# A change to a kernel

A Trainium2 kernel in raw Bass. Each change is traced through the code before it is run; then its result is given, and at the end why.

## The inputs

From the reference program:

~~~python
kernel_name = 'mk_vit_tower_d1_tok_img1024_r4_0bef9e'
~~~

The reference program's inputs, by name, type and shape:

~~~text
x: float32 [4, 512, 256, 4]
L0_tok_weight: float32 [256, 4]
L0_tok_weighted_sum: float32 [256, 256]
L0_attn_W_in: float32 [256, 1024]
L0_attn_conv_w: float32 [512, 1, 4]
L0_attn_conv_b: float32 [512]
L0_attn_W_x: float32 [512, 96]
L0_attn_W_dt: float32 [64, 512]
L0_attn_b_dt: float32 [512]
L0_attn_A_log: float32 [512, 16]
L0_attn_Dp: float32 [512]
L0_attn_W_out: float32 [512, 256]
L0_ffn_W_router: float32 [256, 4]
L0_ffn_W1: float32 [4, 256, 1024]
L0_ffn_b1: float32 [4, 1024]
L0_ffn_Wo: float32 [1024, 256]
L0_ffn_bo: float32 [256]
L0_ffn_ln_gamma: float32 [256]
L0_ffn_ln_beta: float32 [256]
~~~

## The kernel

This version passes the check below. Parts that the changes do not touch are left out, as marked.

~~~python
import concourse.bass as bass
from concourse import mybir
from contextlib import ExitStack
P = 128
BATCH, SEQ = 4, 512
IN, TAPD, D = 256, 4, 256
KT = IN * TAPD // P
DC = D // P
LAYERS = 4
STEPS = LAYERS * BATCH
INNER, STATE, CONV, RANK = 512, 16, 4, 64
NI = INNER // P
TC = SEQ // P
EXPERTS, FF = 4, 1024
FC = FF // P
XPROJ = RANK + 2 * STATE
GROUP = 2
NG = STATE // GROUP
HALF = NI // 2
RING = 6
LAG = 2
DUB = 3
POOL_B = (6, 7, 10, 12)
ACT_B = tuple(s for s in range(STATE) if s not in POOL_B)
def build(nc, x_t, ws_t, w_t, w_in, conv_w, conv_b, w_x, w_dt, b_dt, a_log, d_skip, w_out,
          w_router, w1, b1, wo, bo, gamma, beta, out):
    f32 = mybir.dt.float32
    ALU = mybir.AluOpType
    ACT = mybir.ActivationFunctionType
    h_dram = nc.dram_tensor("h_dram", (BATCH, P, DC, SEQ), f32, kind="Internal").ap()
    x_dram = nc.dram_tensor("x_dram", (STEPS + BATCH, P, DC, SEQ), f32, kind="Internal").ap()
    bc_dram = nc.dram_tensor("bc_dram", (STEPS, 2 * STATE, SEQ), f32, kind="Internal").ap()
    ctx = ExitStack()
    with ctx:
        def sem(name):
            return ctx.enter_context(nc.semaphore(name))
        def tensors(stack):
            def sb(name, shape):
                return stack.enter_context(nc.sbuf_tensor(name, shape, f32))
            def pb(name, shape):
                return stack.enter_context(nc.psum_tensor(name, shape, f32))
            return sb, pb
        sb, _ = tensors(ctx)
        ident = sb("ident", [P, P])
        ones = sb("ones", [P, P])
        mean_w = sb("mean_w", [P, P])
        w_in_sb = sb("w_in_sb", [P, DC, 2 * INNER])
        w_x_sb = sb("w_x_sb", [P, NI, XPROJ])
        w_dt_sb = sb("w_dt_sb", [RANK, INNER])
        w_out_sb = sb("w_out_sb", [P, NI, D])
        conv_w_sb = sb("conv_w_sb", [P, NI, CONV])
        vec_sb = sb("vec_sb", [P, 3, NI])
        neg_a = sb("neg_a", [P, NI, STATE])
        ident_ready = sem("ident_ready")
        ones_ready = sem("ones_ready")
        weights_in = sem("weights_in")
        wout_in = sem("wout_in")
        x_stored = sem("x_stored")
        h_stored = sem("h_stored")
        mam = ExitStack()
        with mam:
            sb, pb = tensors(mam)
            xt = sb("xt", [P, DC, SEQ])
            xn = sb("xn", [P, DC, SEQ])
            norm = sb("norm", [P, TC])
            half_power = sb("half_power", [P, TC])
            diag_skip = sb("diag_skip", [P, NI, P])
            u = sb("u", [P, 2, NI, SEQ])
            delta = sb("delta", [P, 2, NI, SEQ])
            du = sb("du", [P, NI, SEQ])
            du_t = sb("du_t", [P, 2, TC, INNER])
            gate_t = sb("gate_t", [P, 2, TC, INNER])
            dbl = sb("dbl", [XPROJ, SEQ])
            b_t = sb("b_t", [P, 2, TC, STATE])
            dub_t = sb("dub_t", [P, DUB, TC, INNER])
            hid = sb("hid", [P, RING, NI, SEQ])
            tok_norm = sb("tok_norm", [P, TC])
            c_rep = sb("c_rep", [P, 2, GROUP, SEQ])
            yg_t = sb("yg_t", [P, NI, TC, P])
            y_d = sb("y_d", [P, NI, SEQ])
            x_out = sb("x_out", [P, DC, SEQ])
            y_all = pb("y_all", [P, NI, SEQ])
            y_ps = [y_all[:, d, :] for d in range(NI)]
            b_ps = [pb(f"b_ps{d}", [P, SEQ]) for d in range(2)]
            bank_a = pb("bank_a", [P, SEQ])
            bank_b = pb("bank_b", [P, SEQ])
            ws = dub_t[:, 0, :, :].rearrange("p a b -> p (a b)").rearrange("p (k o) -> p k o", k=KT)
            wc = dub_t[:, 1, :, :].rearrange("p a b -> p (a b)").rearrange("p (k o) -> p k o", k=KT)
# ... lines 89 to 106 left out
            f_hbb = [dub_t[:, 2, DC * (b % 2):DC * (b % 2) + DC, :] for b in range(BATCH)]
            f_rows = [(dbl if b % 2 == 0 else w_dt_sb)[0:EXPERTS, :] for b in range(BATCH)]
            f_sq = yg_t[:, 0:DC, :, :].rearrange("p a b c -> p a (b c)")
            f_tsq = yg_t[:, DC:2 * DC, :, :].rearrange("p a b c -> p a (b c)")
# ... lines 111 to 115 left out
            def zm(b, e):
                if b % 2:
                    return dub_t[:, e // 2, DC * (e % 2):DC * (e % 2) + DC, :]
                if e < 2:
                    return w_in_sb[:, e, :].rearrange("p (c s) -> p c s", c=DC)
                return u[:, 1, DC * (e - 2):DC * (e - 2) + DC, :]
            def inter(c):
                return hid[:, c // NI, c % NI, :]
# ... lines 124 to 126 left out
            tok_done = sem("tok_done")
            h_ready = sem("h_ready")
            mean_done = sem("mean_done")
            xc_ready = sem("xc_ready")
            sq_ready = sem("sq_ready")
            var_done = sem("var_done")
            ve_ready = sem("ve_ready")
            tok_root_ready = sem("tok_root_ready")
            spread_done = sem("spread_done")
            xo_ready = sem("xo_ready")
            setup = sem("setup")
            half_ready = sem("half_ready")
            a_exp = sem("a_exp")
            x_loaded = sem("x_loaded")
            msq_ready = sem("msq_ready")
            ss_done = sem("ss_done")
            ss_ready = sem("ss_ready")
            norm_ready = sem("norm_ready")
            rs_done = sem("rs_done")
            xn_ready = sem("xn_ready")
            x_done = sem("x_done")
            conv = [sem(f"conv{m}") for m in range(NI)]
            r_done = [sem(f"r_done{tc}") for tc in range(TC)]
            gate_ready = sem("gate_ready")
            u_ready = sem("u_ready")
            wx_done = sem("wx_done")
            dbl_ready = sem("dbl_ready")
            bc_stored = sem("bc_stored")
            c_in = [sem("c_in0"), sem("c_in1")]
            bt_done = sem("bt_done")
# ... lines 157 to 208 left out
            PICKS = 9
            def live(k):
                return 0 <= k < STEPS
            def inner(k):
                return 0 <= k < STEPS - 1
            with nc.Block() as block:
                @block.sync
                def _(sp):
# ... lines 217 to 219 left out
                    def load_tok(b):
                        if b >= 2:
                            sp.wait_ge(tok_done, DC * (b - 1))
                        sp.dma_start(hid[:, 2 * (b % 2):2 * (b % 2) + 2, :, :], x_t[b].rearrange("p (r d) s -> p r d s", r=2))\
                            .then_inc(xT_in[b % 2], 16)
                    def store_h(b):
                        sp.wait_ge(h_ready, b + 1)
                        sp.dma_start(h_dram[b], h_tok[b % 2]).then_inc(h_stored, 16)
                    def store_tok(b):
                        sp.wait_ge(xo_ready, b + 1)
                        sp.dma_start(x_dram[b], x_tok[b % 2]).then_inc(x_stored, 16)
                    load_tok(0)
                    load_tok(1)
                    sp.dma_start(w_in_sb[:, :, :], w_in.rearrange("(c p) n -> p c n", p=P)).then_inc(weights_in, 16)
                    sp.dma_start(w_x_sb[:, :, :], w_x.rearrange("(c p) n -> p c n", p=P)).then_inc(weights_in, 16)
                    sp.dma_start(w_dt_sb[:, :], w_dt).then_inc(weights_in, 16)
                    sp.dma_start(neg_a[:, :, :], a_log.rearrange("(c p) n -> p c n", p=P)).then_inc(weights_in, 16)
                    sp.dma_start(vec_sb[:, 0, :], conv_b).then_inc(weights_in, 16)
                    sp.dma_start(vec_sb[:, 1, :], b_dt).then_inc(weights_in, 16)
                    sp.dma_start(vec_sb[:, 2, :], d_skip).then_inc(weights_in, 16)
                    sp.dma_start(conv_w_sb[:, :, :], conv_w.rearrange("(c p) a n -> p c (a n)", p=P)).then_inc(weights_in, 16)
                    store_h(0)
                    load_tok(2)
                    sp.dma_start(w_out_sb[:, :, :], w_out.rearrange("(c p) n -> p c n", p=P)).then_inc(wout_in, 16)
                    load_tok(3)
                    store_h(1)
                    store_tok(1)
                    def load_x(k):
                        sp.wait_ge(xn_ready, k)
                        sp.wait_ge(x_stored, 16 * max(k, BATCH - 1) if k > 1 else 16)
                        sp.dma_start(xt[:, :, :], x_dram[k]).then_inc(x_loaded, 16)
                    def store_bc(k):
                        sp.wait_ge(dbl_ready, k + 1)
                        sp.dma_start(bc_dram[k], dbl[RANK:, :]).then_inc(bc_stored, 16)
                    def load_c(k, g):
                        n = NG * k + g
                        if g == 0:
                            sp.wait_ge(bc_stored, 16 * (k + 1))
                        if n >= 2:
                            sp.wait_ge(hc_ready, 2 * GROUP * (n - 1))
                        sp.dma_start(c_rep[:, n % 2, :, :],
                                     bc_dram[k, STATE + g * GROUP:STATE + (g + 1) * GROUP].partition_broadcast(P))\
                            .then_inc(c_in[n % 2], 16)
                    def store_x(k):
                        sp.wait_ge(x_out_ready, DC * (k + 1))
                        sp.dma_start(x_dram[k + BATCH], x_out[:, :, :]).then_inc(x_stored, 16)
# ... lines 266 to 269 left out
                    def load_w1(e):
                        if e == 0:
                            sp.wait_ge(skip_done, NI * (STEPS - 1))
                            sp.wait_ge(dut_done, TC * STEPS)
                            sp.wait_ge(decay_ready, NI * STATE * (STEPS - 1))
                            sp.wait_ge(b_ready, NI * STATE * (STEPS - 1))
                        sp.dma_start(w1_sb[e].rearrange("p (c x) s -> p c x s", c=DC),
                                     w1[e].rearrange("(c p) (x s) -> p c x s", p=P, x=2)).then_inc(w1_in, 16)
                    def load_wo():
                        sp.wait_ge(gated, NI * (STEPS - 1))
                        sp.dma_start(wo_sb.rearrange("p a (b o) -> p a b o", b=2),
                                     wo.rearrange("(a b p) o -> p a b o", p=P, b=2)).then_inc(w1_in, 16)
# ... lines 282 to 294 left out
                    def store_out(b):
                        sp.wait_ge(res_ready, b + 1)
                        sp.dma_start(out[b], f_res).then_inc(res_stored, 16)
# ... lines 298 to 329 left out
                    for b in range(1, BATCH):
                        store_out(b)
                    sp.wait_ge(res_stored, 16 * BATCH)
                @block.gpsimd
                def _(pool):
                    nc.gpsimd.memset(ident[:, :], 0.0).then_inc(ident_ready, 1)
                    pool.wait_ge(ident_ready, 1)
                    nc.gpsimd.affine_select(out=ident[:, :], in_=ident[:, :], compare_op=ALU.not_equal,
                                            fill=1.0, base=0, pattern=[[-1, P]], channel_multiplier=1)\
                        .then_inc(ident_ready, 1)
                    nc.gpsimd.memset(ones[:, :], 1.0).then_inc(ones_ready, 1)
                    nc.gpsimd.memset(mean_w[:, :], 1.0 / D).then_inc(ones_ready, 1)
                    nc.gpsimd.memset(half_power[:, :], -0.5).then_inc(half_ready, 1)
                    pool.wait_ge(half_ready, 1)
                    def tok_root(b):
                        pool.wait_ge(ve_ready, b + 1)
                        nc.gpsimd.tensor_tensor(tok_norm[:, :], tok_norm[:, :], half_power[:, :], ALU.pow)\
                            .then_inc(tok_root_ready, 1)
                    def root(k):
                        pool.wait_ge(ss_ready, k + 1)
                        nc.gpsimd.tensor_tensor(norm[:, :], norm[:, :], half_power[:, :], ALU.pow).then_inc(norm_ready, 1)
                    def times_u(k, half):
                        pool.wait_ge(delta_ready, NI * k + HALF * (half + 1))
                        if k:
                            pool.wait_ge(dut_done, TC * k)
                        rows = slice(half * HALF, (half + 1) * HALF)
                        nc.gpsimd.tensor_tensor(du[:, rows, :], delta[:, k % 2, rows, :], u[:, k % 2, rows, :],
                                                ALU.mult).then_inc(du_ready, 1)
                    def times_b(k, s):
                        i = STATE * k + s
                        if s == POOL_B[0]:
                            pool.wait_ge(du_t_ready, TC * (k + 1))
                            pool.wait_ge(b_t_ready, k + 1)
                        pool.wait_ge(b_ready, NI * (i - DUB + 1))
                        for tc in range(TC):
                            nc.gpsimd.tensor_scalar(dub_t[:, i % DUB, tc, :], du_t[:, k % 2, tc, :],
                                                    b_t[:, k % 2, tc, s:s + 1], 1.0, ALU.mult, ALU.mult).then_inc(dub_pool, 1)
                    def times_c(k, s, half):
                        n = NG * k + s // GROUP
                        if half == 0 and s % GROUP == 0:
                            pool.wait_ge(c_in[n % 2], 16 * (n // 2 + 1))
                        pool.wait_ge(scanned, NI * (STATE * k + s) + HALF * (half + 1))
                        part = hid[:, (STATE * k + s) % RING, half * HALF:(half + 1) * HALF, :]
                        nc.gpsimd.tensor_tensor(part, part, c_rep[:, n % 2, s % GROUP, :].unsqueeze(1)
                                                .broadcast_to([P, HALF, SEQ]), ALU.mult).then_inc(hc_ready, 1)
                    def head_root(b):
                        pool.wait_ge(f_ve_ready, b + 1)
                        nc.gpsimd.tensor_tensor(f_norm[:, 0, :], f_norm[:, 0, :], half_power[:, :], ALU.pow).then_inc(f_root_ready, 1)
                    def tail_root(b):
                        pool.wait_ge(t_ve_ready, b + 1)
                        nc.gpsimd.tensor_tensor(f_norm[:, 1, :], f_norm[:, 1, :], half_power[:, :], ALU.pow).then_inc(t_root_ready, 1)
                    def bias_beta(b):
                        pool.wait_ge(h2_ready, b + 1)
                        if b == 0:
                            pool.wait_ge(summed, NI * STEPS * STATE)
                        if b >= 2:
                            pool.wait_ge(res_ready, b - 1)
                        for m in range(DC):
                            last = nc.gpsimd.tensor_scalar(f_hbb[b][:, m, :], f_hb[b][:, m, :], fvec[:, 2, m:m + 1], 1.0, ALU.add, ALU.mult)
                        last.then_inc(hbb_ready, 1)
                    TOK_ROOT_AT = {(-2, 15): 1, (-1, 8): 2, (-1, 13): 3}
# ... lines 391 to 416 left out
                def _(act):
                    def h_copy(b):
                        act.wait_ge(tok_done, DC * (b + 1))
                        if b >= 2:
                            act.wait_ge(h_stored, 16 * (b - 1))
                            act.wait_ge(xc_ready, b - 1)
                        nc.scalar.activation(h_tok[b % 2], y_all[:, DC * (b % 2):DC * (b % 2) + DC, :], ACT.Copy).then_inc(h_ready, 1)
                    def tok_square(b):
                        act.wait_ge(xc_ready, b + 1)
                        if b:
                            act.wait_ge(var_done, b)
                        nc.scalar.activation(sq_tok, xc_tok, ACT.Square).then_inc(sq_ready, 1)
                    H_COPY_AT = {(-2, 9): 1, (-1, 5): 2, (-1, 10): 3}
                    TOK_SQUARE_AT = {(-2, 13): 1, (-1, 7): 2, (-1, 12): 3}
                    h_copy(0)
                    tok_square(0)
                    act.wait_ge(weights_in, 8 * 16)
                    nc.scalar.activation(neg_a[:, :, :], neg_a[:, :, :], ACT.Exp).then_inc(a_exp, 1)
                    def square(k):
                        if k:
                            act.wait_ge(x_loaded, 16 * k)
                        else:
                            act.wait_ge(xo_ready, 1)
                        if k:
                            for tc in range(TC):
                                act.wait_ge(r_done[tc], k)
                        nc.scalar.activation(xn[:, :, :], xt[:, :, :], ACT.Square).then_inc(msq_ready, 1)
                    def silu(k, m):
                        act.wait_ge(conv[m], CONV * (k + 1))
                        nc.scalar.activation(u[:, k % 2, m, :], u[:, k % 2, m, :], ACT.Silu).then_inc(u_ready, 1)
                    def gate(k, tc):
                        act.wait_ge(r_done[tc], k + 1)
                        if k >= 2:
                            act.wait_ge(gated, NI * (k - 1))
                        nc.scalar.activation(gate_t[:, k % 2, tc, :], (bank_a if tc % 2 == 0 else bank_b)[:, :], ACT.Silu)\
                            .then_inc(gate_ready, 1)
                    def dbl_copy(k):
                        act.wait_ge(wx_done, k + 1)
                        if k:
                            act.wait_ge(bc_stored, 16 * k)
                        nc.scalar.activation(dbl[:, :], bank_a[0:XPROJ, :], ACT.Copy).then_inc(dbl_ready, 1)
                    def softplus(k, d):
                        act.wait_ge(wdt_done, NI * k + d + 1)
                        nc.scalar.activation(delta[:, k % 2, d, :], (bank_a if d % 2 == 0 else bank_b)[:, :], ACT.Softplus,
                                             bias=vec_sb[:, 1, d:d + 1]).then_inc(delta_ready, 1)
                    def du_copy(k, tc):
                        act.wait_ge(dut_done, TC * k + tc + 1)
                        nc.scalar.activation(du_t[:, k % 2, tc, :], bank_a[:, :], ACT.Copy).then_inc(du_t_ready, 1)
                    def y_copy(k, dc):
                        act.wait_ge(back_done, NI * k + dc + 1)
                        nc.scalar.activation(y_d[:, dc, :], (bank_b if dc < 2 else bank_a)[:, :], ACT.Copy).then_inc(y_ready, 1)
                    def x_copy(k, m):
                        act.wait_ge(wout_done, DC * k + m + 1)
                        if m == 0:
                            act.wait_ge(x_stored, 16 * (k + BATCH - 1))
                        nc.scalar.activation(x_out[:, m, :], bank_a[:, :], ACT.Copy).then_inc(x_out_ready, 1)
                    def decay(k, s):
                        i = STATE * k + s
# ... lines 475 to 496 left out
                    def head_square(b):
                        act.wait_ge(z_centered, b + 1)
                        if b:
                            act.wait_ge(f_var_done, b)
                        if b == 1:
                            act.wait_ge(back_done, NI * STEPS)
                        nc.scalar.activation(f_sq if b else zm(0, 0), f_z[b], ACT.Square).then_inc(f_sq_ready, 1)
                    def rows_copy(b):
                        act.wait_ge(rows_done, b + 1)
                        nc.scalar.activation(f_rows[b], bank_b[0:EXPERTS, :], ACT.Copy).then_inc(rows_ready, 1)
                    def tail_square(b):
                        act.wait_ge(y_centered, b + 1)
                        if b:
                            act.wait_ge(t_var_done, b)
                        nc.scalar.activation(f_tsq, f_y, ACT.Square).then_inc(t_sq_ready, 1)
                    def gelu(b, c):
                        act.wait_ge(work_done, FC * b + c + 1)
                        if b and c == 0:
                            act.wait_ge(out_done, b)
                        nc.scalar.activation(inter(c), work_ps[c % 4], ACT.Gelu).then_inc(gelu_ready, 1)
                    def last_y_copy(dc):
                        act.wait_ge(back_done, NI * (STEPS - 1) + dc + 1)
                        nc.scalar.activation(y_d[:, dc, :], y_ps[DC + dc % 2], ACT.Copy).then_inc(y_ready, 1)
                    def last_x_copy(m):
                        act.wait_ge(wout_done, DC * (STEPS - 1) + m + 1)
                        if m == 0:
                            act.wait_ge(x_stored, 16 * (STEPS + BATCH - 2))
                        nc.scalar.activation(x_out[:, m, :], y_ps[DC + m], ACT.Copy).then_inc(x_out_ready, 1)
                    act.wait_ge(setup, 6)
                    for k in range(-2, STEPS):
# ... lines 527 to 596 left out
                    tail_square(BATCH - 1)
                @block.vector
                def _(dve):
                    def center(b):
                        dve.wait_ge(mean_done, b + 1)
                        if b:
                            dve.wait_ge(xo_ready, b)
                        nc.vector.tensor_tensor(xc_tok, h_tok[b % 2], mean_ps[:, :].unsqueeze(1).broadcast_to([P, DC, SEQ]),
                                                ALU.subtract).then_inc(xc_ready, 1)
                    def variance(b):
                        dve.wait_ge(var_done, b + 1)
                        nc.vector.tensor_scalar(tok_norm[:, :], var_ps[:, 0:TC], 1e-5, None, ALU.add).then_inc(ve_ready, 1)
                    def tok_scale(b):
                        dve.wait_ge(spread_done, b + 1)
                        if b == 3:
                            dve.wait_ge(x_stored, 16)
                        nc.vector.tensor_tensor(x_tok[b % 2] if b else xt[:, :, :], xc_tok,
                                                var_ps[:, :].unsqueeze(1).broadcast_to([P, DC, SEQ]), ALU.mult).then_inc(xo_ready, 1)
                    CENTER_AT = {(-2, 11): 1, (-1, 6): 2, (-1, 11): 3}
                    VARIANCE_AT = {(-2, 15): 1, (-1, 8): 2, (-1, 13): 3}
                    TOK_SCALE_AT = {(-1, 1): 1, (-1, 10): 2, (-1, 15): 3}
                    dve.wait_ge(tw_in, 2 * TAPD * 16)
                    nc.vector.tensor_tensor(wc, ws, wd.unsqueeze(1).broadcast_to([P, KT, D]), ALU.mult).then_inc(wc_ready, 1)
                    center(0)
                    variance(0)
                    tok_scale(0)
                    dve.wait_ge(a_exp, 1)
                    nc.vector.tensor_scalar(neg_a[:, :, :], neg_a[:, :, :], -1.0, None, ALU.mult).then_inc(setup, 1)
                    dve.wait_ge(ident_ready, 2)
                    for d in range(NI):
                        nc.vector.tensor_scalar(diag_skip[:, d, :], ident[:, :], vec_sb[:, 2, d:d + 1], None, ALU.mult)\
                            .then_inc(setup, 1)
                    nc.vector.memset(yg_t[:, 0, 0, 0:1], 0.0).then_inc(setup, 1)
                    def mean_square(k):
                        dve.wait_ge(ss_done, k + 1)
                        if k:
                            dve.wait_ge(rs_done, k)
                        nc.vector.tensor_scalar(norm[:, :], bank_a[:, 0:TC], 1e-24, 1.0 / D,
                                                ALU.max, ALU.mult).then_inc(ss_ready, 1)
                    def normalize(k):
                        dve.wait_ge(rs_done, k + 1)
                        if k:
                            dve.wait_ge(x_loaded, 16 * k)
                        nc.vector.tensor_tensor(xn[:, :, :], xt[:, :, :], bank_b[:, :].unsqueeze(1).broadcast_to([P, DC, SEQ]),
                                                ALU.mult).then_inc(xn_ready, 1)
                    def tap(k, m, t):
                        if t == 0:
                            dve.wait_ge(x_done, NI * k + m + 1)
                            if k >= 2:
                                dve.wait_ge(skip_done, NI * (k - 2) + m + 1)
                            nc.vector.tensor_scalar(u[:, k % 2, m, :], bank_b[:, :], conv_w_sb[:, m, CONV - 1:CONV],
                                                    vec_sb[:, 0, m:m + 1], ALU.mult, ALU.add).then_inc(conv[m], 1)
                        else:
                            w = CONV - 1 - t
                            dve.wait_ge(conv[m], CONV * k + t)
                            nc.vector.scalar_tensor_tensor(u[:, k % 2, m, t:], bank_b[:, 0:SEQ - t], conv_w_sb[:, m, w:w + 1],
                                                           u[:, k % 2, m, t:], ALU.mult, ALU.add).then_inc(conv[m], 1)
                    def b_copy(k):
                        dve.wait_ge(bt_done, k + 1)
                        nc.vector.tensor_copy(b_t[:, k % 2, :, :], bank_b[:, 0:TC * STATE]
                                              .rearrange("p (a b) -> p a b", a=TC)).then_inc(b_t_ready, 1)
                    def gating(k, dc):
                        dve.wait_ge(summed, NI * (STATE * (k + 1) - 1) + dc + 1)
                        dve.wait_ge(gate_ready, TC * (k + 1))
                        if k:
                            dve.wait_ge(back_done, NI * (k - 1) + dc + 1)
                        nc.vector.tensor_tensor(yg_t[:, dc, :, :], y_ps[dc][:, :].rearrange("p (a b) -> p a b", a=TC),
                                                gate_t[:, k % 2, :, dc * P:(dc + 1) * P], ALU.mult).then_inc(gated, 1)
                    TAP_AT = {(9, 2): (0, 0), (9, 3): (0, 1), (10, 0): (0, 2), (10, 1): (0, 3),
# ... lines 666 to 668 left out
                    LATE_TAP_AT = {(0, 0): (3, 2), (0, 1): (3, 3)}
                    MASK_AT = {(13, 1): 0, (14, 0): 1, (14, 3): 2, (15, 1): 3}
                    GATING_AT = {(1, 1): 0, (1, 2): 1, (1, 3): 2, (2, 0): 3}
                    tt = nc.vector.tensor_tensor
                    wide = [P, DC, SEQ]
                    def residual(b):
                        dve.wait_ge(hx_in[b], 32)
                        tt(f_hb[b], f_hb[b], f_xb[b], ALU.add).then_inc(h2_ready, 1)
                    def head_center(b):
                        dve.wait_ge(f_mean_done, b + 1)
                        if b == 3:
                            dve.wait_ge(fy_ready, 1)
                        tt(f_z[b], f_hb[b], (bank_a if b else bank_b)[:, :].unsqueeze(1).broadcast_to(wide), ALU.subtract)\
                            .then_inc(z_centered, 1)
                    def head_variance(b):
                        dve.wait_ge(f_var_done, b + 1)
                        nc.vector.tensor_scalar(f_norm[:, 0, :], bank_b[:, 0:TC], 1e-5, None, ALU.add).then_inc(f_ve_ready, 1)
                    def head_scale(b):
                        dve.wait_ge(f_spread_done, b + 1)
                        tt(f_z[b], f_z[b], bank_b[:, :].unsqueeze(1).broadcast_to(wide), ALU.mult).then_inc(z_ready, 1)
                    def choose(b):
                        def step(n):
                            dve.wait_ge(pick, PICKS * b + n)
                        dve.wait_ge(logits_done, b + 1)
                        if b:
                            dve.wait_ge(zm_ready, EXPERTS * b)
                        nc.vector.tensor_copy(logit[:, :, :], bank_b[:, 0:TC * EXPERTS].rearrange("p (t e) -> p t e", t=TC)).then_inc(pick, 1)
                        step(1)
                        tt(top[:, :, :], logit[:, :, 0:2], logit[:, :, 2:4], ALU.max).then_inc(pick, 1)
# ... lines 698 to 701 left out
                        step(4)
                        nc.vector.tensor_scalar(left[:, :], chosen[:, :, 0], -1.0, 1.0, ALU.mult, ALU.add).then_inc(pick, 1)
                        step(5)
                        tt(chosen[:, :, 1:3], chosen[:, :, 1:3], left[:, :].unsqueeze(2).broadcast_to([P, TC, 2]), ALU.mult).then_inc(pick, 1)
                        step(6)
                        nc.vector.scalar_tensor_tensor(chosen[:, :, 2], chosen[:, :, 1], 0.5, chosen[:, :, 2], ALU.is_lt, ALU.mult).then_inc(pick, 1)
                        tt(best[:, :], left[:, :], chosen[:, :, 1], ALU.subtract).then_inc(pick, 1)
                        step(8)
# ... lines 710 to 720 left out
                    def tail_y(b):
                        dve.wait_ge(out_done, b + 1)
                        if b:
                            dve.wait_ge(res_ready, b)
                        for m in range(DC):
                            ins = nc.vector.scalar_tensor_tensor(f_y[:, m, :], out_ps[:, m, :], fvec[:, 0, m:m + 1], f_z[b][:, m, :],
                                                                 ALU.add, ALU.add)
                        ins.then_inc(fy_ready, 1)
                    def tail_center(b):
                        dve.wait_ge(t_mean_done, b + 1)
                        tt(f_y, f_y, bank_a[:, :].unsqueeze(1).broadcast_to(wide), ALU.subtract).then_inc(y_centered, 1)
                    def tail_variance(b):
                        dve.wait_ge(t_var_done, b + 1)
                        nc.vector.tensor_scalar(f_norm[:, 1, :], bank_a[:, 0:TC], 1e-12, None, ALU.add).then_inc(t_ve_ready, 1)
                    def tail_scale(b):
                        dve.wait_ge(t_spread_done, b + 1)
                        tt(f_y, f_y, bank_a[:, :].unsqueeze(1).broadcast_to(wide), ALU.mult).then_inc(y_scaled, 1)
                    def finish(b):
                        dve.wait_ge(y_scaled, b + 1)
                        dve.wait_ge(hbb_ready, b + 1)
                        if b:
                            dve.wait_ge(res_stored, 16 * b)
                        for m in range(DC):
                            ins = nc.vector.scalar_tensor_tensor(f_res[:, m, :], f_y[:, m, :], fvec[:, 1, m:m + 1], f_hbb[b][:, m, :],
                                                                 ALU.mult, ALU.add)
                        ins.then_inc(res_ready, 1)
# ... lines 747 to 815 left out
                def _(pe):
                    def token_product(b, m, part):
                        if m == 0 and part == 0:
                            pe.wait_ge(xT_in[b % 2], 16 * (b // 2 + 1))
                            if b >= 2:
                                pe.wait_ge(h_ready, b - 1)
                        for kc in range(2 * part, 2 * part + 2):
                            last = nc.tensor.matmul(y_all[:, DC * (b % 2) + m, :], wc[:, kc, m * P:(m + 1) * P],
                                                    hid[:, 2 * (b % 2) + kc // NI, kc % NI, :], start=kc == 0, stop=kc == KT - 1)
                        if part == 3:
                            last.then_inc(tok_done, 1)
                    def tok_mean(b):
                        pe.wait_ge(h_ready, b + 1)
                        if b:
                            pe.wait_ge(xc_ready, b)
                        for m in range(DC):
                            last = nc.tensor.matmul(mean_ps[:, :], mean_w[:, :], h_tok[b % 2][:, m, :], start=m == 0, stop=m == DC - 1)
                        last.then_inc(mean_done, 1)
                    def tok_var(b):
                        pe.wait_ge(sq_ready, b + 1)
                        if b:
                            pe.wait_ge(xo_ready, b)
                        for t in range(TC):
                            for c in range(DC):
                                last = nc.tensor.matmul(var_ps[:, t:t + 1], sq_tok[:, c, t * P:(t + 1) * P], mean_w[:, 0:1],
                                                        start=c == 0, stop=c == DC - 1, skip_group_check=True)
                        last.then_inc(var_done, 1)
                    def tok_spread(b):
                        pe.wait_ge(tok_root_ready, b + 1)
                        for t in range(TC):
                            last = nc.tensor.transpose(var_ps[:, t * P:(t + 1) * P], tok_norm[:, t:t + 1].broadcast_to([P, P]),
                                                       ident[:, :])
                        last.then_inc(spread_done, 1)
                    TOKEN_AT = {(-2, 6, 0): (1, 1, 1), (-2, 8, 2): (1, 1, 2), (-2, 9, 2): (1, 1, 3), (-2, 10, 2): (2, 0, 0),
# ... lines 850 to 853 left out
                    TOK_MEAN_AT = {(-2, 10, 3): 1, (-1, 5, 2): 2, (-1, 10, 3): 3}
                    TOK_VAR_AT = {(-2, 14, 0): 1, (-1, 7, 3): 2, (-1, 12, 1): 3}
                    TOK_SPREAD_AT = {(-2, 15, 3): 1, (-1, 9, 3): 2, (-1, 14, 1): 3}
# ... lines 857 to 859 left out
                    for m in range(DC):
                        for part in range(4):
                            token_product(0, m, part)
                    token_product(1, 0, 0)
                    tok_mean(0)
                    token_product(1, 0, 1)
                    token_product(1, 0, 2)
                    tok_var(0)
                    token_product(1, 0, 3)
                    tok_spread(0)
                    token_product(1, 1, 0)
                    pe.wait_ge(weights_in, 8 * 16)
                    def squares(k):
                        pe.wait_ge(msq_ready, k + 1)
                        if k:
                            pe.wait_ge(dbl_ready, k)
                        for t in range(TC):
                            for c in range(DC):
                                last = nc.tensor.matmul(bank_a[:, t:t + 1], xn[:, c, t * P:(t + 1) * P],
                                                        ones[:, 0:1], start=c == 0, stop=c == DC - 1, skip_group_check=True)
                        last.then_inc(ss_done, 1)
                    def spread_norm(k):
                        pe.wait_ge(norm_ready, k + 1)
                        if k:
                            pe.wait_ge(delta_ready, NI * k)
                        for t in range(TC):
                            last = nc.tensor.transpose(bank_b[:, t * P:(t + 1) * P], norm[:, t:t + 1].broadcast_to([P, P]),
                                                       ident[:, :])
                        last.then_inc(rs_done, 1)
                    def in_x(k, m, c):
                        if c == 0:
                            if m == 0:
                                pe.wait_ge(xn_ready, k + 1)
                            else:
                                pe.wait_ge(conv[m - 1], CONV * (k + 1))
                        ins = nc.tensor.matmul(bank_b[:, :], w_in_sb[:, c, m * P:(m + 1) * P], xn[:, c, :],
                                               start=c == 0, stop=c == DC - 1)
                        if c == DC - 1:
                            ins.then_inc(x_done, 1)
                    def in_r(k, tc, c):
                        if c == 0:
# ... lines 901 to 906 left out
                            if tc >= 2:
                                pe.wait_ge(gate_ready, TC * k + tc - 1)
                        ins = nc.tensor.matmul((bank_a if tc % 2 == 0 else bank_b)[:, :], xn[:, c, tc * P:(tc + 1) * P],
                                               w_in_sb[:, c, INNER:], start=c == 0, stop=c == DC - 1)
                        if c == DC - 1:
                            ins.then_inc(r_done[tc], 1)
                    def to_x(k, d):
                        if d == 0:
                            pe.wait_ge(u_ready, NI * (k + 1))
                            pe.wait_ge(gate_ready, TC * k + 3)
                        ins = nc.tensor.matmul(bank_a[0:XPROJ, :], w_x_sb[:, d, :], u[:, k % 2, d, :],
                                               start=d == 0, stop=d == NI - 1)
                        if d == NI - 1:
                            ins.then_inc(wx_done, 1)
                    def b_turn(k):
                        pe.wait_ge(dbl_ready, k + 1)
                        pe.wait_ge(gate_ready, TC * (k + 1))
                        if k >= 2:
                            pe.wait_ge(y_ready, NI * (k - 2) + 2)
                        rows = slice(RANK, RANK + STATE)
                        for c in range(TC):
                            last = nc.tensor.matmul(bank_b[:, c * STATE:(c + 1) * STATE], dbl[rows, c * P:(c + 1) * P],
                                                    ident[rows, rows], start=True, stop=True)
                        last.then_inc(bt_done, 1)
                    def to_delta(k, d):
                        if d == 0:
                            pe.wait_ge(dbl_ready, k + 1)
                            if live(k + 1):
                                pe.wait_ge(ss_ready, k + 2)
                        if d == 1:
                            pe.wait_ge(b_t_ready, k + 1)
                        if d >= 2:
                            pe.wait_ge(delta_ready, NI * k + d - 1)
                        nc.tensor.matmul((bank_a if d % 2 == 0 else bank_b)[:, :], w_dt_sb[:, d * P:(d + 1) * P], dbl[0:RANK, :],
                                         start=True, stop=True).then_inc(wdt_done, 1)
                    def du_turn(k, tc):
                        if tc == 0:
                            pe.wait_ge(du_ready, 2 * (k + 1))
                            pe.wait_ge(delta_ready, NI * k + 3)
                            if k >= 2:
                                pe.wait_ge(y_ready, NI * (k - 1))
                        else:
                            pe.wait_ge(du_t_ready, TC * k + tc)
                        for d in range(NI):
                            last = nc.tensor.transpose(bank_a[:, d * P:(d + 1) * P], du[:, d, tc * P:(tc + 1) * P], ident[:, :])
                        last.then_inc(dut_done, 1)
                    def back(k, dc):
# ... lines 954 to 966 left out
                        for c in range(TC):
                            last = nc.tensor.transpose((bank_b if dc < 2 else bank_a)[:, c * P:(c + 1) * P],
                                                       yg_t[:, dc, c, :], ident[:, :])
                        last.then_inc(back_done, 1)
                    def out_x(k, m, d):
                        if d == 0:
# ... lines 973 to 978 left out
                            else:
                                pe.wait_ge(x_out_ready, DC * k + 1)
                        ins = nc.tensor.matmul(bank_a[:, :], w_out_sb[:, d, m * P:(m + 1) * P], y_d[:, d, :],
                                               start=d == 0, stop=d == NI - 1)
                        if d == NI - 1:
                            ins.then_inc(wout_done, 1)
                    def b_states(k, s, d):
                        i = STATE * k + s
                        if d == 0:
                            if s in ACT_B:
                                pe.wait_ge(dub_act, TC * (len(ACT_B) * k + ACT_B.index(s) + 1))
                            else:
                                pe.wait_ge(dub_pool, TC * (len(POOL_B) * k + POOL_B.index(s) + 1))
                        if NI * i + d >= 2:
                            pe.wait_ge(scanned, NI * i + d - 1)
                        for c in range(TC):
                            last = nc.tensor.transpose(b_ps[d % 2][:, c * P:(c + 1) * P],
                                                       dub_t[:, i % DUB, c, d * P:(d + 1) * P], ident[:, :])
                        last.then_inc(b_ready, 1)
                    def sum_states(k, s, d):
# ... lines 999 to 1003 left out
                        for c in range(TC):
                            last = nc.tensor.matmul(y_ps[d][:, c * P:(c + 1) * P], hid[:, i % RING, d, c * P:(c + 1) * P],
                                                    ident[:, :], start=s == 0 and c == 0, stop=s == STATE - 1,
                                                    is_transpose=True, skip_group_check=True)
                        last.then_inc(summed, 1)
                    def skip(k, d):
                        for c in range(TC):
                            last = nc.tensor.matmul(y_ps[d][:, c * P:(c + 1) * P], u[:, k % 2, d, c * P:(c + 1) * P],
                                                    diag_skip[:, d, :], start=False, stop=False, skip_group_check=True)
                        last.then_inc(skip_done, 1)
                    X_AT = {(9, 0): (0, 0), (9, 1): (0, 1), (11, 0): (1, 0), (11, 1): (1, 1),
                            (13, 0): (2, 0), (13, 1): (2, 1), (15, 0): (3, 0), (15, 1): (3, 1)}
                    R_AT = {(0, 3): (1, 0), (1, 0): (1, 1), (1, 1): (0, 0), (1, 2): (0, 1),
                            (2, 3): (2, 0), (3, 0): (2, 1), (3, 1): (3, 0), (3, 2): (3, 1)}
                    WX_AT = {(4, 0): 0, (4, 1): 1, (4, 3): 2, (5, 0): 3}
                    WDT_AT = {(6, 1): 0, (6, 2): 1, (7, 1): 2, (7, 2): 3}
                    DUT_AT = {(9, 2): 0, (10, 1): 1, (11, 0): 2, (11, 2): 3}
                    BACK_AT = {(4, 2): 0, (5, 1): 1, (8, 0): 2, (8, 2): 3}
                    OUT_AT = {(12, 2): (0, 0), (12, 3): (0, 1), (13, 2): (0, 2), (14, 0): (0, 3),
                              (14, 3): (1, 0), (15, 2): (1, 1)}
                    LATE_OUT_AT = {(0, 0): (1, 2), (0, 1): (1, 3)}
                    SKIP_AT = {(2, 1): 0, (2, 2): 1, (10, 0): 2, (10, 2): 3}
                    def head_mean(b):
                        pe.wait_ge(h2_ready, b + 1)
                        if b == 0:
                            pe.wait_ge(y_ready, NI * (STEPS - 2) + 2)
                        if b == 1:
                            pe.wait_ge(x_out_ready, DC * (STEPS - 1))
                        if b >= 2:
                            pe.wait_ge(zm_ready, EXPERTS * b)
                        for m in range(DC):
                            last = nc.tensor.matmul((bank_a if b else bank_b)[:, :], mean_w[:, :], f_hb[b][:, m, :],
                                                    start=m == 0, stop=m == DC - 1)
                        last.then_inc(f_mean_done, 1)
                    def head_var(b):
                        pe.wait_ge(f_sq_ready, b + 1)
                        if b:
                            pe.wait_ge(zm_ready, EXPERTS * b)
                        for t in range(TC):
                            for c in range(DC):
                                last = nc.tensor.matmul(bank_b[:, t:t + 1], (f_sq if b else zm(0, 0))[:, c, t * P:(t + 1) * P],
                                                        mean_w[:, 0:1], start=c == 0, stop=c == DC - 1, skip_group_check=True)
                        last.then_inc(f_var_done, 1)
                    def head_spread(b):
                        pe.wait_ge(f_root_ready, b + 1)
                        for t in range(TC):
                            last = nc.tensor.transpose(bank_b[:, t * P:(t + 1) * P], f_norm[:, 0, t:t + 1].broadcast_to([P, P]),
                                                       ident[:, :])
                        last.then_inc(f_spread_done, 1)
                    def logits(b):
                        pe.wait_ge(z_ready, b + 1)
                        if b == 0:
                            pe.wait_ge(fw_small, 5 * 16)
                        for t in range(TC):
                            for c in range(DC):
                                last = nc.tensor.matmul(bank_b[:, t * EXPERTS:(t + 1) * EXPERTS], f_z[b][:, c, t * P:(t + 1) * P],
                                                        wr_sb[:, c, :], start=c == 0, stop=c == DC - 1, skip_group_check=True)
                        last.then_inc(logits_done, 1)
                    def rows(b):
                        pe.wait_ge(pick, PICKS * (b + 1))
                        for t in range(TC):
                            last = nc.tensor.transpose(bank_b[0:EXPERTS, t * P:(t + 1) * P], chosen[:, t, :], ident[:, :])
                        last.then_inc(rows_done, 1)
# ... lines 1067 to 1108 left out
                    def tail_mean(b):
                        pe.wait_ge(fy_ready, b + 1)
                        if b + 2 < BATCH:
                            pe.wait_ge(z_centered, b + 3)
                        elif b == BATCH - 1:
                            pe.wait_ge(y_scaled, b)
                        for m in range(DC):
                            last = nc.tensor.matmul(bank_a[:, :], mean_w[:, :], f_y[:, m, :], start=m == 0, stop=m == DC - 1)
                        last.then_inc(t_mean_done, 1)
                    def tail_var(b):
                        pe.wait_ge(t_sq_ready, b + 1)
                        for t in range(TC):
                            for c in range(DC):
                                last = nc.tensor.matmul(bank_a[:, t:t + 1], f_tsq[:, c, t * P:(t + 1) * P], mean_w[:, 0:1],
                                                        start=c == 0, stop=c == DC - 1, skip_group_check=True)
                        last.then_inc(t_var_done, 1)
                    def tail_spread(b):
                        pe.wait_ge(t_root_ready, b + 1)
                        for t in range(TC):
                            last = nc.tensor.transpose(bank_a[:, t * P:(t + 1) * P], f_norm[:, 1, t:t + 1].broadcast_to([P, P]),
                                                       ident[:, :])
                        last.then_inc(t_spread_done, 1)
                    def last_back(dc):
                        if dc >= 2:
                            pe.wait_ge(y_ready, NI * (STEPS - 1) + dc - 1)
                        pe.wait_ge(gated, NI * STEPS)
                        for c in range(TC):
                            last = nc.tensor.transpose(y_ps[DC + dc % 2][:, c * P:(c + 1) * P], yg_t[:, dc, c, :], ident[:, :])
                        last.then_inc(back_done, 1)
                    def last_out(m):
                        pe.wait_ge(y_ready, NI * STEPS)
                        for d in range(NI):
                            last = nc.tensor.matmul(y_ps[DC + m], w_out_sb[:, d, m * P:(m + 1) * P], y_d[:, d, :],
                                                    start=d == 0, stop=d == NI - 1)
                        last.then_inc(wout_done, 1)
                    MASK_AT = {(13, 0): 0, (13, 3): 1, (14, 2): 2, (15, 0): 3}
# ... lines 1145 to 1265 left out
_INS = ["L0_attn_W_in", "L0_attn_conv_w", "L0_attn_conv_b", "L0_attn_W_x", "L0_attn_W_dt", "L0_attn_b_dt",
        "L0_attn_A_log", "L0_attn_Dp", "L0_attn_W_out", "L0_ffn_W_router", "L0_ffn_W1", "L0_ffn_b1",
        "L0_ffn_Wo", "L0_ffn_bo", "L0_ffn_ln_gamma", "L0_ffn_ln_beta"]
def kernel(**inputs):
# ... lines 1270 to 1283 left out
    for name, a in laid.items():
        arrays[name] = np.ascontiguousarray(a)
        args.append(nc.dram_tensor(name, a.shape, mybir.dt.float32, kind="ExternalInput").ap())
    out = nc.dram_tensor("out", (BATCH, P, DC, SEQ), mybir.dt.float32, kind="ExternalOutput").ap()
# ... lines 1288 to 1291 left out
~~~

## The check

Each version is built for the chip and then run in the instruction-level simulator with its race detector on. The run must end, and the outputs must be finite and agree with the reference within bounds. A version can fail by a data race, a semaphore race, a deadlock, NaN or inf, wrong values, a read of memory that it has not written, or a refusal by the build. The simulator fills memory that was never written with NaN and refuses most reads of bytes that still belong to an earlier tile. The race detector takes semaphore waits and drains, with what follows from them, as order. Queue order serves between TensorE's matmuls and transposes, except in the row-tile case below; on another engine it does not order a compute instruction's write after an earlier compute instruction's read, whatever the distance. It also counts as data races, when nothing orders them, two engines on one PSUM bank and 32-partition quadrant, reads included; two matmuls from different row tiles of one tiling mode into one bank and quadrant; and two Pool instructions in which different Q7 cores both read or both write the same 16 partitions, the cores being counted from each operand's start partition. A wait on an engine's compute instruction covers its earlier compute instructions. Most reads of SBUF or PSUM bytes last written under another tensor's name are refused, padding included.

## Change 1, to the kernel above

~~~diff
--- before.py
+++ after.py
@@ -46,7 +46,7 @@
         mean_w = sb("mean_w", [P, P])
         w_in_sb = sb("w_in_sb", [P, DC, 2 * INNER])
         w_x_sb = sb("w_x_sb", [P, NI, XPROJ])
-        w_dt_sb = sb("w_dt_sb", [RANK, INNER])
+        w_dt_sb = sb("w_dt_sb", [P, INNER])
         w_out_sb = sb("w_out_sb", [P, NI, D])
         conv_w_sb = sb("conv_w_sb", [P, NI, CONV])
         vec_sb = sb("vec_sb", [P, 3, NI])
@@ -70,7 +70,7 @@
             du = sb("du", [P, NI, SEQ])
             du_t = sb("du_t", [P, 2, TC, INNER])
             gate_t = sb("gate_t", [P, 2, TC, INNER])
-            dbl = sb("dbl", [XPROJ, SEQ])
+            dbl = sb("dbl", [P, SEQ])
             b_t = sb("b_t", [P, 2, TC, STATE])
             dub_t = sb("dub_t", [P, DUB, TC, INNER])
             hid = sb("hid", [P, RING, NI, SEQ])
@@ -136,6 +136,7 @@
             xo_ready = sem("xo_ready")
             setup = sem("setup")
             half_ready = sem("half_ready")
+            pad_ready = sem("pad_ready")
             a_exp = sem("a_exp")
             x_loaded = sem("x_loaded")
             msq_ready = sem("msq_ready")
@@ -232,7 +233,7 @@
                     load_tok(1)
                     sp.dma_start(w_in_sb[:, :, :], w_in.rearrange("(c p) n -> p c n", p=P)).then_inc(weights_in, 16)
                     sp.dma_start(w_x_sb[:, :, :], w_x.rearrange("(c p) n -> p c n", p=P)).then_inc(weights_in, 16)
-                    sp.dma_start(w_dt_sb[:, :], w_dt).then_inc(weights_in, 16)
+                    sp.dma_start(w_dt_sb[0:RANK, :], w_dt).then_inc(weights_in, 16)
                     sp.dma_start(neg_a[:, :, :], a_log.rearrange("(c p) n -> p c n", p=P)).then_inc(weights_in, 16)
                     sp.dma_start(vec_sb[:, 0, :], conv_b).then_inc(weights_in, 16)
                     sp.dma_start(vec_sb[:, 1, :], b_dt).then_inc(weights_in, 16)
@@ -250,7 +251,7 @@
                         sp.dma_start(xt[:, :, :], x_dram[k]).then_inc(x_loaded, 16)
                     def store_bc(k):
                         sp.wait_ge(dbl_ready, k + 1)
-                        sp.dma_start(bc_dram[k], dbl[RANK:, :]).then_inc(bc_stored, 16)
+                        sp.dma_start(bc_dram[k], dbl[RANK:XPROJ, :]).then_inc(bc_stored, 16)
                     def load_c(k, g):
                         n = NG * k + g
                         if g == 0:
@@ -454,7 +455,7 @@
                         act.wait_ge(wx_done, k + 1)
                         if k:
                             act.wait_ge(bc_stored, 16 * k)
-                        nc.scalar.activation(dbl[:, :], bank_a[0:XPROJ, :], ACT.Copy).then_inc(dbl_ready, 1)
+                        nc.scalar.activation(dbl[0:XPROJ, :], bank_a[0:XPROJ, :], ACT.Copy).then_inc(dbl_ready, 1)
                     def softplus(k, d):
                         act.wait_ge(wdt_done, NI * k + d + 1)
                         nc.scalar.activation(delta[:, k % 2, d, :], (bank_a if d % 2 == 0 else bank_b)[:, :], ACT.Softplus,
@@ -615,6 +616,8 @@
                     CENTER_AT = {(-2, 11): 1, (-1, 6): 2, (-1, 11): 3}
                     VARIANCE_AT = {(-2, 15): 1, (-1, 8): 2, (-1, 13): 3}
                     TOK_SCALE_AT = {(-1, 1): 1, (-1, 10): 2, (-1, 15): 3}
+                    nc.vector.memset(w_dt_sb[RANK:, :], 0.0).then_inc(pad_ready, 1)
+                    nc.vector.memset(dbl[XPROJ:, :], 0.0).then_inc(pad_ready, 1)
                     dve.wait_ge(tw_in, 2 * TAPD * 16)
                     nc.vector.tensor_tensor(wc, ws, wd.unsqueeze(1).broadcast_to([P, KT, D]), ALU.mult).then_inc(wc_ready, 1)
                     center(0)
@@ -869,6 +872,7 @@
                     tok_spread(0)
                     token_product(1, 1, 0)
                     pe.wait_ge(weights_in, 8 * 16)
+                    pe.wait_ge(pad_ready, 2)
                     def squares(k):
                         pe.wait_ge(msq_ready, k + 1)
                         if k:
@@ -923,10 +927,9 @@
                         pe.wait_ge(gate_ready, TC * (k + 1))
                         if k >= 2:
                             pe.wait_ge(y_ready, NI * (k - 2) + 2)
-                        rows = slice(RANK, RANK + STATE)
                         for c in range(TC):
-                            last = nc.tensor.matmul(bank_b[:, c * STATE:(c + 1) * STATE], dbl[rows, c * P:(c + 1) * P],
-                                                    ident[rows, rows], start=True, stop=True)
+                            last = nc.tensor.matmul(bank_b[:, c * STATE:(c + 1) * STATE], dbl[:, c * P:(c + 1) * P],
+                                                    ident[:, RANK:RANK + STATE], start=True, stop=True)
                         last.then_inc(bt_done, 1)
                     def to_delta(k, d):
                         if d == 0:
@@ -937,7 +940,7 @@
                             pe.wait_ge(b_t_ready, k + 1)
                         if d >= 2:
                             pe.wait_ge(delta_ready, NI * k + d - 1)
-                        nc.tensor.matmul((bank_a if d % 2 == 0 else bank_b)[:, :], w_dt_sb[:, d * P:(d + 1) * P], dbl[0:RANK, :],
+                        nc.tensor.matmul((bank_a if d % 2 == 0 else bank_b)[:, :], w_dt_sb[:, d * P:(d + 1) * P], dbl[:, :],
                                          start=True, stop=True).then_inc(wdt_done, 1)
                     def du_turn(k, tc):
                         if tc == 0:
@@ -1014,11 +1017,11 @@
                     X_AT = {(9, 0): (0, 0), (9, 1): (0, 1), (11, 0): (1, 0), (11, 1): (1, 1),
                             (13, 0): (2, 0), (13, 1): (2, 1), (15, 0): (3, 0), (15, 1): (3, 1)}
                     R_AT = {(0, 3): (1, 0), (1, 0): (1, 1), (1, 1): (0, 0), (1, 2): (0, 1),
-                            (2, 3): (2, 0), (3, 0): (2, 1), (3, 1): (3, 0), (3, 2): (3, 1)}
+                            (3, 0): (2, 0), (3, 1): (2, 1), (3, 2): (3, 0), (3, 3): (3, 1)}
                     WX_AT = {(4, 0): 0, (4, 1): 1, (4, 3): 2, (5, 0): 3}
                     WDT_AT = {(6, 1): 0, (6, 2): 1, (7, 1): 2, (7, 2): 3}
                     DUT_AT = {(9, 2): 0, (10, 1): 1, (11, 0): 2, (11, 2): 3}
-                    BACK_AT = {(4, 2): 0, (5, 1): 1, (8, 0): 2, (8, 2): 3}
+                    BACK_AT = {(4, 2): 0, (5, 1): 1, (8, 0): 2, (8, 3): 3}
                     OUT_AT = {(12, 2): (0, 0), (12, 3): (0, 1), (13, 2): (0, 2), (14, 0): (0, 3),
                               (14, 3): (1, 0), (15, 2): (1, 1)}
                     LATE_OUT_AT = {(0, 0): (1, 2), (0, 1): (1, 3)}
~~~

### Trace

1. Hunks in order.
- `w_dt_sb` goes from `[RANK, INNER]` to `[P, INNER]`, 64 to 128 partitions.
- `dbl` goes from `[XPROJ, SEQ]` to `[P, SEQ]`, 96 to 128 partitions.
- New semaphore `pad_ready`.
- The weight DMA now targets `w_dt_sb[0:RANK, :]`.
- `store_bc` reads `dbl[RANK:XPROJ, :]`.
- `dbl_copy` writes `dbl[0:XPROJ, :]`.
- VectorE gains two memsets: `w_dt_sb[RANK:, :]` and `dbl[XPROJ:, :]`, each incrementing `pad_ready`.
- TensorE gains `pe.wait_ge(pad_ready, 2)`.
- `b_turn` contracts over all 128 partitions of `dbl` against `ident[:, RANK:RANK + STATE]`, into `bank_b`.
- `to_delta` contracts over 128 partitions, into `bank_a`/`bank_b`.
- `R_AT`: tc=2 and tc=3 move one slot later, to (3,0) through (3,3).
- `BACK_AT`: dc=3 moves from (8,2) to (8,3).

2. Space. Both tensors keep their free size: 512 fp32, 2048 bytes per partition. A tensor with fewer partitions takes its bytes on all 128 anyway, so per-partition use does not grow.

3. Shapes of the narrowed accesses. `w_dt` is 64 by 512 and meets `w_dt_sb[0:64, :]`. `dbl[64:96, :]` is 32 rows and `bc_dram[k]` is `(2 * STATE, SEQ)` = 32 by 512. `dbl[0:96, :]` matches `bank_a[0:96, :]`. All three cover exactly the bytes they covered before.

4. The memsets. `w_dt_sb[64:128]` starts at partition 64 and spans 64; `dbl[96:128]` starts at 96 and spans 32. These are fp32 writes to SBUF by VectorE, with no tensor inputs. Could they collide with the DMA into `w_dt_sb`? That DMA writes partitions 0-63. `dbl_copy` writes 0-95 of `dbl`, and `rows_copy` writes `f_rows`, which is `[0:EXPERTS, :]` of either tensor, rows 0-3. None meets the padding rows. The next VectorE instruction, building `wc`, writes `dub_t`.

5. Who waits for the padding? `pad_ready` gets one increment per memset, total 2, and the wait is for 2, so no single increment can satisfy it early. The wait precedes the TensorE main loop, hence every `b_turn` and `to_delta`. Does it add a cycle? The memsets are the first VectorE instructions among the printed ones, placed before `dve.wait_ge(tw_in, ...)`, and wait on nothing. TensorE cannot be held by them. No other printed wait uses the name, and nothing clears it.

6. Values in `to_delta`. The stationary operand is `w_dt_sb[:, d * P:(d + 1) * P]`, K=128, M=128; the moving operand is `dbl[:, :]`, K=128, N=512. Rows 0-63 give the old sum. Rows 64-95 hold B and C times weight rows that are zero. Rows 96-127 are zero times zero. Can a NaN come in through zero times garbage? Rows 0-95 were all written by `dbl_copy(k)`, because `pe.wait_ge(dbl_ready, k + 1)` is taken at d=0, and the rest are memset. Everything is written under its own name, so the product equals the old one while B and C are finite.

7. Values in `b_turn`. The output is the sum over p of `dbl[p, c*128+j] * ident[p, 64+n]` for n in 0..15. The identity selects p = 64+n, that is B row n, as the old K=16 product did. The shape is 128 by 16 at `bank_b[:, c*16:(c+1)*16]`, 64 columns in all, as `b_copy` reads. `ident` is fully written by `affine_select`, and TensorE already uses all of it in the opening `tok_spread(0)`. Start partition and K are now both 0/128, so the row tile at 64 disappears. `rows` as a local slice has no other use in `b_turn`.

8. Is the wider read of `dbl` in `b_turn` ordered against the next writer? `b_turn(k)` reads rows 0-63 too. The writer is `dbl_copy(k+1)`, after `wx_done` reaches k+2, incremented by `to_x(k+1, 3)`. That is a TensorE instruction of the following pass, and a wait on it covers earlier TensorE instructions. `rows_copy(b)` waits for `rows_done`, later still on TensorE. The same holds for the weight rows that `f_rows` overlays for odd b.

9. `R_AT`, tc=2. For a middle step, `in_r(k, 2, 0)` now runs at (3,0), after it stood at (2,3). Its wait is `gate_ready >= 4k+1`. Since tc=1 precedes tc=0 in the table, could one gate satisfy it while `gate(k, 0)` still reads `bank_a`? The ACT order and six lines of `in_r` are left out. Moving later on TensorE keeps every wait that previously stood in front, so what ordered the write before orders it now. The wait for tc=3 is 4k+2, and it starts at (3,2) where it stood at (3,1).

10. What follows tc=3? It ends at (3,3) with `r_done[3]`. `to_x` d=0 at (4,0) waits `gate_ready >= 4k+3` before `bank_a`, and `b_turn` waits for 4k+4 before `bank_b`. Still, `back` dc=0 writes `bank_b` at (4,2). Its head is partly left out; the `gate(k, 3)` read it must follow is the same ACT instruction as before, and the moved matmuls still precede (4,2) on TensorE. The slots (3,0) to (3,3) clash with no printed key of `WX_AT` or `SKIP_AT`.

11. Can the delay close a cycle with ACT? `gate(k, 2)` and `gate(k, 3)` stand in unseen ACT positions and wait for `r_done`. A cycle needs ACT to sit on `gate(k, 3)` while TensorE, at or before (3,3), needs a later ACT product such as `dub_act`. The ring `DUB = 3` lets ACT run ahead of `b_states` by up to three states, since `times_b` waits `b_ready >= NI * (i - DUB + 1)`. One slot of slip fits that slack, yet the ACT loop is not printed, so a small risk stays.

12. `BACK_AT` dc=3 to (8,3). It writes `bank_a`. Its predecessor dc=2 at (8,0) uses the same bank, so a later slot only helps. The next `bank_a` writer is `du_turn` tc=0 at (9,2), waiting `y_ready >= NI * (k - 1)`. With k = 5 that is 16, all four copies of step 3, the dc=3 copy included. So the moved transpose and its evacuation precede (9,2). At (9,0) `in_x` uses `bank_b`, untouched. The first `out_x` at (12,2) has four slots less one of margin. `y_copy` dc=3 may hold ACT one slot longer, the same kind of risk as step 11.

13. Weighing. Padding is written, waited for and zero-valued; shapes and partition starts are legal; the moved TensorE work goes later, with its readers behind counts that include it. The riskiest new access is the read of `dbl[96:128]` by `b_turn` and `to_delta`, closed by `pe.wait_ge(pad_ready, 2)`. The remaining danger is a stall on the unseen ACT schedule, ranked first among failures as a deadlock. The forecast is that the version passes.

Verdict before the run: it passes the check (chance of passing: 84 in 100).

### Result

The version passed the check. It also gave the right result on a Trainium2 chip.

## Why change 1 passed

A near version failed with a data race:

~~~text
RaceCondition: Serialization hazard (Pool instruction with Q7 core 4 writing SBUF partitions 64-79 then Pool instruction with Q7 core 0 writing SBUF partitions 64-79): the earlier instruction is Pool instruction #9 and engine Pool is only synchronized with Pool instructions through #5 when the current instruction issues; two Q7 cores both reading, or both writing, the same 16 SBUF partitions at the same time can corrupt data and hang the Pool engine (seen on trn2 hardware). Make the Pool engine wait for the earlier instruction's completion before it issues the current one.
Earlier instruction:
[cut]
~~~

From that version to this one:

~~~diff
--- before.py
+++ after.py
@@ -341,6 +341,4 @@
                     nc.gpsimd.memset(ones[:, :], 1.0).then_inc(ones_ready, 1)
                     nc.gpsimd.memset(mean_w[:, :], 1.0 / D).then_inc(ones_ready, 1)
-                    nc.gpsimd.memset(w_dt_sb[RANK:, :], 0.0).then_inc(pad_ready, 1)
-                    nc.gpsimd.memset(dbl[XPROJ:, :], 0.0).then_inc(pad_ready, 1)
                     nc.gpsimd.memset(half_power[:, :], -0.5).then_inc(half_ready, 1)
                     pool.wait_ge(half_ready, 1)
@@ -619,4 +617,6 @@
                     VARIANCE_AT = {(-2, 15): 1, (-1, 8): 2, (-1, 13): 3}
                     TOK_SCALE_AT = {(-1, 1): 1, (-1, 10): 2, (-1, 15): 3}
+                    nc.vector.memset(w_dt_sb[RANK:, :], 0.0).then_inc(pad_ready, 1)
+                    nc.vector.memset(dbl[XPROJ:, :], 0.0).then_inc(pad_ready, 1)
                     dve.wait_ge(tw_in, 2 * TAPD * 16)
                     nc.vector.tensor_tensor(wc, ws, wd.unsqueeze(1).broadcast_to([P, KT, D]), ALU.mult).then_inc(wc_ready, 1)
~~~

The riskiest new access is the TensorE read of the padding rows, `dbl[96:128]` in `b_turn` and both tensors' padding in `to_delta`. Two VectorE memsets write those rows under the tensors' own names, each incrementing `pad_ready`, and `pe.wait_ge(pad_ready, 2)` stands before the first reader. Zero weight rows 64-127 cancel B and C in `to_delta`; the identity columns 64-79 select B in `b_turn`.

The choice of engine matters as much. The near version issued the same memsets on Pool, directly behind `memset(mean_w[:, :], 1.0 / D)`, with no wait between. By the check's rule, Q7 cores are counted from each operand's start partition. For an operand starting at 0, partitions 64-79 belong to core 4. For `w_dt_sb[RANK:, :]`, starting at 64, they belong to core 0. The later instruction is therefore that memset; the earlier is likely the `mean_w` memset, since the message names only #9. The Trainium skill's GPSIMD page likewise says consecutive Pool instructions are no barrier between cores.

On VectorE there are no Q7 cores to conflict. The remaining printed Pool setup writes all start at partition 0, so each core keeps its own partitions.

The trace in hindsight. The forecast was right. Steps 4 to 7 decided it: disjoint padding writes, a count of 2, and zero products. The trace never asked why the memsets sit on VectorE, so the Q7 ownership hazard that the near version met went unexamined.

Step 12 is false in "four slots less one of margin": with slots 0 to 3 per state, (8,2) to (12,2) is 16 slots, and (8,3) to (12,2) is 15.

Steps 11 and 12 rested on the unprinted ACT loop and, for the "next `bank_a` writer", on the unprinted placement of `squares`. The pass settles both doubts about a stall, for this schedule. Step 11 also takes the lead of ACT from `times_b`, which is a Pool function; the ACT counterpart is not printed. Step 9 leaned on unprinted lines of `in_r`.

To carry over. When padding rows are zeroed by a memset starting above partition 0, check the engine: on Pool, a neighbouring write with another start partition can give the same 16 partitions to a different Q7 core, and then a completion wait or an explicit drain is needed. Then check that the reader waits for every memset.
